# A change to a kernel

A Trainium2 kernel in raw Bass. Each change is traced through the code before it is run; then its result is given, and at the end why.

## The inputs

From the reference program:

~~~python
kernel_name = 'mk_seq_postln_d1_jaxref_r4_f91004'
_drawn_inputs = setup_inputs
def setup_inputs(seed: int=0):
    np.random.seed(seed)
    _w = jnp.asarray
    def _L0_attn_setup():
        import jax, jax.numpy as jnp
        import numpy as np
        B_SZ, L, D, N, R = (2, 512, 512, 128, 128)
        key = jax.random.key(seed)
        ks = jax.random.split(key, 8)
        s = lambda k, shape: jax.random.normal(k, shape, jnp.float32) * 0.02
        return {'x': jax.random.normal(ks[0], (B_SZ, L, D), jnp.float32), 'norm_w': jnp.ones((D,), jnp.float32), 'select_proj_w': s(ks[1], (D, D)), 'select_proj_b': jnp.zeros((D,), jnp.float32), 'select_gate': jnp.ones((D,), jnp.float32), 'x_proj_w': s(ks[2], (R + 2 * N, D)), 'dt_proj_w': s(ks[3], (D, R)), 'dt_proj_b': jnp.zeros((D,), jnp.float32), 'A_log': s(ks[4], (D, N)), 'D_param': jnp.ones((D,), jnp.float32), 'out_proj_w': s(ks[5], (D, D))}
    _L0_attn_in = _L0_attn_setup()
    def _L0_ffn_setup():
        import jax, jax.numpy as jnp
        import numpy as np
        DIM_IN = 512
        DIM_HIDDEN = 2048
        key = jax.random.key(seed)
        k_x, k_g, k_u, k_d = jax.random.split(key, 4)
        s_in = 1.0 / np.sqrt(DIM_IN)
        s_hid = 1.0 / np.sqrt(DIM_HIDDEN)
        x = jax.random.normal(k_x, (4, 512, DIM_IN), dtype=jnp.float32)
        w_gate = jax.random.uniform(k_g, (DIM_HIDDEN, DIM_IN), jnp.float32, -s_in, s_in)
        w_up = jax.random.uniform(k_u, (DIM_HIDDEN, DIM_IN), jnp.float32, -s_in, s_in)
        w_down = jax.random.uniform(k_d, (DIM_IN, DIM_HIDDEN), jnp.float32, -s_hid, s_hid)
        return {'x': x, 'w_gate': w_gate, 'w_up': w_up, 'w_down': w_down}
    _L0_ffn_in = _L0_ffn_setup()
    _d = {'L0_attn_x': _L0_attn_in['x'], 'L0_attn_norm_w': _L0_attn_in['norm_w'], 'L0_attn_select_proj_w': _L0_attn_in['select_proj_w'], 'L0_attn_select_proj_b': _L0_attn_in['select_proj_b'], 'L0_attn_select_gate': _L0_attn_in['select_gate'], 'L0_attn_x_proj_w': _L0_attn_in['x_proj_w'], 'L0_attn_dt_proj_w': _L0_attn_in['dt_proj_w'], 'L0_attn_dt_proj_b': _L0_attn_in['dt_proj_b'], 'L0_attn_A_log': _L0_attn_in['A_log'], 'L0_attn_D_param': _L0_attn_in['D_param'], 'L0_attn_out_proj_w': _L0_attn_in['out_proj_w'], 'L0_ffn_w_gate': _L0_ffn_in['w_gate'], 'L0_ffn_w_up': _L0_ffn_in['w_up'], 'L0_ffn_w_down': _L0_ffn_in['w_down']}
    _x0 = _d['L0_attn_x']
    _d['L0_attn_x'] = jax.random.normal(jax.random.fold_in(jax.random.key(seed), 1), (2, 1024, 512), dtype=_x0.dtype)
    del _x0
    return _d
def setup_inputs(seed=0):
    import zlib
    import numpy as np
    out = dict(_drawn_inputs(seed))
    spreads = {'L0_attn_norm_w': (1.0, 0.2),
     'L0_attn_select_proj_b': (0.0, 0.8),
     'L0_attn_select_gate': (1.0, 0.6),
     'L0_attn_dt_proj_b': (0.0, 0.8),
     'L0_attn_D_param': (1.0, 0.2)}
    factors = {'L0_attn_dt_proj_w': 8.0, 'L0_attn_A_log': 38.692}
    for name, (base, spread) in spreads.items():
        noise = np.random.default_rng([zlib.crc32(name.encode()), seed]).standard_normal(out[name].shape)
        drawn = base * np.exp(spread * noise) if base else spread * noise
        out[name] = jnp.asarray(drawn.astype(out[name].dtype))
    for name, factor in factors.items():
        out[name] = (out[name] * factor).astype(out[name].dtype)
    return out
~~~

## The kernel

This version passes the check below. Parts that the changes do not touch are left out, as marked.

~~~python
from contextlib import ExitStack
import concourse.bass as bass
from concourse import mybir
BATCH, SEQ, D, N, R, HID = 2, 1024, 512, 128, 128, 2048
P = 128
KB = D // P
TB = 128
CHUNKS = SEQ // TB
TC = BATCH * TB
TOK = BATCH * SEQ
HB = HID // P
XP = R + 2 * N
NV = 4
G = 4
GP = P // G
BS = 4
PAIR = 2
COLS = BATCH * BS * GP
BLOCKS = SEQ // BS
TILES_P = KB // PAIR * BLOCKS
PER_CHUNK = TB // BS
A_RING = 4
CS = 8
# ... lines 24 to 32 stand in the diff
SLOTS = 2
HB_RING = 4
TILES_14 = 3
TILES_IN_A = 16
def exp_slot(q):
    return max(4 * q - 8 * (A_RING - 1), 2 * (q - 2))
EXP_AT = {exp_slot(q): q for q in range(2, TILES_P)}
P_AT = {exp_slot(q) - (2 if exp_slot(q) > 2 * (q - 2) else 0): q for q in range(2, TILES_P)}
DEXP_AHEAD = 8
EMPTIED_BY = {"ms": "root", "sel": "gate", "xp": "xpc", "dtp": "pre", "ut": "utc", "yt": "ymc", "outp": "ln1",
              "vt": "vtc", "gu": "act", "down": "dnc", "back": "ln2"}
PARTS = {"sel": 2, "outp": 2, "gu": 2, "down": 4}
AHEAD = ("ms", "sel", "xp", "dtp", "ut")
# ... lines 46 to 52 stand in the diff
        yield from [("sel", 2 * j, 3), ("sel", 2 * j + 1, 4), ("gate", j, 1)]
    yield "mask", 0, 1
    yield "mask", 1, 3
    for j in range(2):
        yield "xs", j, 0
# ... lines 58 to 64 stand in the diff
UNITS = CHUNKS + 1
def halves(x):
# ... lines 67 to 73 stand in the diff
    for w in ws:
# ... lines 75 to 90 stand in the diff
    yield "rest", 0, 2 * wide
# ... lines 92 to 116 stand in the diff
        if first and slot < emptied:
            thread[0] = emptied
            continue
        if first:
            place = slot
            for s, _, g in stages:
                if s == EMPTIED_BY[stage]:
# ... lines 124 to 129 stand in the diff
            while taken.get(group, 0) + columns > 4 * P:
                group += 1
            taken[group] = taken.get(group, 0) + columns
            plan.setdefault(GROUP * group, []).append((stage, x, j))
            thread[0] = thread[0] if star else GROUP * (group + 1)
        else:
            plan.setdefault(slot, []).append((stage, x, j))
# ... lines 137 to 142 left out
def build(nc, xT, x_rows, vecs, d_row, sel_wT, xproj_wT, dt_wT, out_wT, A_log, gu_w, down_w, out_rows):
# ... lines 144 to 146 left out
    ctx = ExitStack()
    with ctx:
        def sb(name, shape):
            return ctx.enter_context(nc.sbuf_tensor(name, shape, f32))
        def ps(name, shape):
            return ctx.enter_context(nc.psum_tensor(name, shape, f32))
# ... lines 153 to 159 stand in the diff
        half = sb("half", [P, 1])
        eps_rms = sb("eps_rms", [P, 1])
        eps_ln = sb("eps_ln", [P, 1])
        vec = sb("vec", [P, NV, KB])
        half_gate = sb("half_gate", [P, KB])
        half_gate_bias = sb("half_gate_bias", [P, KB])
# ... lines 166 to 172 left out
        BCt = [sb(f"BCt{i}", [P, 2, TC]) for i in range(2)]
        dexp = sb("dexp", [P, E_RING, PAIR * BATCH, BS, GP])
        a = sb("a", [P, A_RING, BATCH, BS, D])
        u_bc = sb("u_bc", [P, U_RING, BATCH * D])
# ... lines 177 to 179 left out
        pre = sb("pre", [P, 2, TC])
        t_both = sb("t_both", [P, 2, 2, TC])
        t_exp, t_one = t_both[:, 0, :, :], t_both[:, 1, :, :]
        ut_sb = [t.rearrange("p k t -> p (k t)") for t in (t_exp, t_one)]
        rstd = sb("rstd", [P, TC])
        xp_out = rstd
# ... lines 186 to 192 stand in the diff
        sg = sb("sg", [P, HB_RING, TC])
        up = sb("up", [P, HB_RING, TC])
        w_ring = sb("w_ring", [P, W_RING, WT])
        flat_U = U[:, :, :].rearrange("p k t -> p (k t)")
        flat_sel = w_sel[:, :, :].rearrange("p k m -> p (k m)")
        flat_xp = w_xp[:, :, :].rearrange("p k m -> p (k m)")
# ... lines 199 to 202 left out
        def v(x, w):
            return flat_U[:, D:] if x == LAST else v_all[:, w, :]
        def ymodT(x, w):
            return w_dt[:, :] if x == LAST else ymodT_all[:, w, :]
        def squares(x):
            if x == LAST:
                return pre[:, :, :].rearrange("p k t -> p (k t)")
            return gated_all[:, KB:KB + 2, :, :].rearrange("p b w t -> p (b w t)")
# ... lines 211 to 226 left out
        def tile_of(x, j):
            if x == LAST:
                return tiles_14[j % TILES_14]
            if x > LAST:
                flat = a[:, :, :, :, :].rearrange("p i b t d -> p (i b t d)")
                return flat[:, j % TILES_IN_A * WT:(j % TILES_IN_A + 1) * WT]
            return w_ring[:, (TILES * x + j) % W_RING, :]
        def loaded(x, j):
            if x == LAST:
                return d_w14[j % TILES_14], 16 * (j // TILES_14 + 1)
            if x > LAST:
                return d_w15[j % TILES_IN_A], 16 * (j // TILES_IN_A + 1)
            return d_w[(TILES * x + j) % W_RING], 16 * ((TILES * x + j) // W_RING + 1)
# ... lines 240 to 243 left out
        m_ps = banks[:, G:G + BATCH, :]
# ... lines 245 to 247 left out
        d_vec, d_skips, d_wsel, d_wxp, d_wdt, d_alog, d_wout = (
            sem(s) for s in ("d_vec", "d_skips", "d_wsel", "d_wxp", "d_wdt", "d_alog", "d_wout"))
        d_x, d_us = sem("d_x"), sem("d_us")
        d_out = [sem(f"d_out{i}") for i in range(2)]
        d_xt = [sem(f"d_xt{i}") for i in range(2)]
        d_u = [sem(f"d_u{i}") for i in range(U_RING)]
        d_w = [sem(f"d_w{i}") for i in range(W_RING)]
        d_w14 = [sem(f"d_w14_{i}") for i in range(TILES_14)]
        d_w15 = [sem(f"d_w15_{i}") for i in range(TILES_IN_A)]
# ... lines 257 to 270 stand in the diff
        turns, norms = {}, {}
        for c in range(-1, CHUNKS + 1):
            if c == CHUNKS:
                first_tail = len(turns)
            for slot in sorted(plans[c]):
                for stage, x, j in plans[c][slot]:
# ... lines 277 to 283 left out
        def bank(stage, x, j):
            turn = turns[stage, x, j]
            if turn < first_scan:
                return banks_before[turn % len(banks_before)]
            if turn >= first_tail:
                return banks_behind[(turn - first_tail) % len(banks_behind)]
            return work
        def free(stage, x, j):
            turn = turns[stage, x, j]
            if turn < first_scan:
                return turn - len(banks_before) + 1
            if turn >= first_tail:
                return max(first_tail, turn - len(banks_behind) + 1)
# ... lines 297 to 302 stand in the diff
            e.dma_start(w_sel[:, :, :], sel_wT.rearrange("(k p) m -> p k m", p=P)).then_inc(d_wsel, 16)
            e.dma_start(w_xp[:, :, :], xproj_wT.rearrange("(k p) m -> p k m", p=P)).then_inc(d_wxp, 16)
            e.dma_start(w_dt[:, :], dt_wT).then_inc(d_wdt, 16)
            e.dma_start(w_out[:, :, :], out_wT.rearrange("(k p) m -> p k m", p=P)).then_inc(d_wout, 16)
            e.dma_start(d_skip[:, :], d_row.partition_broadcast(P)).then_inc(d_skips, 16)
            def x_window(x, w):
                if x == LAST:
                    e.wait_ge(s_ut, BATCH * CHUNKS)
                elif x:
                    e.wait_ge(s_outp, 2 * min(x, LAST) - 1 + w)
                e.dma_start(x_tok(x, w), x_rows[window_of(x, w)]).then_inc(d_xt[w], 16)
            for t in range(SEQ):
                c, slot = t // TB, t % U_RING
                if t % TB == 0:
                    e.wait_ge(d_us, 16 * BATCH * (c + 1))
                if t >= U_RING:
                    e.wait_ge(s_h, BATCH * (t - U_RING + 1))
                e.dma_start(u_bc[:, slot, :], u_scratch[t, :, :].rearrange("b d -> (b d)").partition_broadcast(P)
                            ).then_inc(d_u[slot], 16)
                if t % TB == TB - 16:
                    for w in halves(c if c < LAST else LAST + 1):
# ... lines 324 to 329 stand in the diff
            T, both = dt[x % 2], slice(2 * j, 2 * j + 2)
            n = 2 * x + j
            if stage == "xn":
                e.wait_ge(s_rms, x + 1)
                e.wait_ge(s_xw, KB * x + 2 * (j + 1))
                e.tensor_tensor(U[:, both, :], U[:, both, :], rstd[:, :].unsqueeze(1).to_broadcast([P, 2, TC]), ALU.mult
                                ).then_inc(s_xn, 1)
            elif stage == "xs":
                e.wait_ge(s_mask, n + 1)
                e.wait_ge(s_sel, 2 * (x + 1))
                e.tensor_tensor(U[:, both, :], U[:, both, :], T[:, both, :], ALU.mult).then_inc(s_xs, 1)
            elif stage == "c1":
                e.wait_ge(s_soft, 5 * (n + 1))
                e.tensor_tensor(t_exp, t_exp, t_one, ALU.subtract).then_inc(s_c1, 1)
            elif stage == "c2":
                e.wait_ge(s_c1, n + 1)
                e.tensor_tensor(T[:, both, :], T[:, both, :], t_exp, ALU.add).then_inc(s_c2, 1)
            elif stage == "c3":
                e.wait_ge(s_c2, n + 1)
                e.wait_ge(s_relu, n + 1)
                e.tensor_tensor(T[:, both, :], T[:, both, :], pre[:, :, :], ALU.add).then_inc(s_dt, 1)
# ... lines 351 to 377 left out
        def gpsimd(e):
# ... lines 379 to 391 left out
            def diagonals(q):
                blk, half_d = q // 2, q % 2
                c, first = blk // PER_CHUNK, BS * (blk % PER_CHUNK)
                if blk % PER_CHUNK == 0:
                    e.wait_ge(s_dt, 2 * c + half_d + 1)
                if q >= E_RING:
                    e.wait_ge(s_p, q - E_RING + 1)
                by_step = dt[c % 2][:, PAIR * half_d:PAIR * (half_d + 1), :].rearrange("p k (b t) -> p (k b) t", b=BATCH)
                shape = [P, PAIR * BATCH, BS, GP]
                e.tensor_tensor(dexp[:, q % E_RING, :, :, :],
                                spread[:, :].unsqueeze(1).unsqueeze(1).to_broadcast(shape),
                                by_step[:, :, first:first + BS].unsqueeze(3).to_broadcast(shape), ALU.mult
                                ).then_inc(s_dexp, 1)
            for q in range(DEXP_AHEAD):
                diagonals(q)
            for t in range(SEQ):
                c = t // TB
                if t % 2 == 0:
                    if t // 2 + DEXP_AHEAD < TILES_P:
                        e.wait_ge(s_m, BATCH * (t + 1))
                        diagonals(t // 2 + DEXP_AHEAD)
                else:
                    for slot in range(SLOTS * (t % TB - 1), SLOTS * (t % TB + 1)):
                        for stage, x, j in plans[c].get(slot, ()):
                            if stage in PIECES:
                                e.wait_ge(s_m, BATCH * (t + 1))
# ... lines 418 to 424 stand in the diff
            e.memset(eps_rms[:, :], 1e-6).then_inc(s_const, 1)
            e.memset(eps_ln[:, :], 1e-5).then_inc(s_const, 1)
            e.wait_ge(d_vec, 16)
            e.tensor_scalar(half_gate[:, :], sel_g, 0.5, None, ALU.mult).then_inc(s_gates, 1)
            e.wait_ge(s_gates, 1)
            e.tensor_tensor(half_gate_bias[:, :], half_gate[:, :], sel_b, ALU.mult).then_inc(s_gates, 1)
# ... lines 431 to 433 left out
            e.wait_ge(s_work, first_scan)
            e.wait_ge(s_zero, 2)
            for t in range(SEQ):
                c, blk, s, tl = t // TB, t // BS, t % BS, t % TB
                if s == 0:
                    e.wait_ge(s_exp, 2 * (blk + 1))
                for b in range(BATCH):
                    if t:
                        e.wait_ge(s_h, BATCH * (t - 1) + b + 1)
                    e.tensor_tensor(m_ps[:, b, :], a[:, blk % A_RING, b, s, :],
                                    h[:, (t - 1) % H_RING, b * D:(b + 1) * D], ALU.mult).then_inc(s_m, 1)
                e.wait_ge(d_u[t % U_RING], 16 * (t // U_RING + 1))
                if t >= H_RING:
# ... lines 447 to 458 stand in the diff
        def scalar(e):
            def log_table():
                e.preload_act_table_set("natural_log_exp_and_others")
            def before(x, stage, j):
                T = dt[x % 2]
                both = slice(2 * j, 2 * j + 2)
                if stage == "x_in":
                    if x:
# ... lines 467 to 478 stand in the diff
                    for k in range(KB):
                        e.activation(U[:, k, :], U[:, k, :], ACT.Copy, scale=norm_w[:, k:k + 1]).then_inc(s_xw, 1)
                elif stage == "root":
                    log_table()
                    e.wait_ge(s_ms, x + 1)
                    if x == 0:
                        e.wait_ge(s_const, 6)
                    else:
                        e.wait_ge(s_dtp, 2 * x)
                    e.activation(rstd[:, :], bank("ms", x, 0)[:, 0:TC], ACT.Ln, bias=eps_rms[:, :]).then_inc(s_work, 1)
                    e.wait_ge(s_work, emptied("ms", x, 0))
                    e.activation(rstd[:, :], rstd[:, :], ACT.Exp, scale=-0.5).then_inc(s_rms, 1)
                elif stage == "gate":
# ... lines 492 to 494 left out
                    for k in (2 * j, 2 * j + 1):
                        last = e.activation(T[:, k, :], bank("sel", x, j)[:, k % 2 * TC:(k % 2 + 1) * TC], ACT.Tanh,
                                            bias=half_gate_bias[:, k:k + 1], scale=half_gate[:, k:k + 1])
                    last.then_inc(s_work, 1)
                elif stage == "mask":
                    e.wait_ge(s_work, emptied("sel", x, j))
                    e.activation(T[:, both, :], T[:, both, :], ACT.Identity, bias=half[:, :], scale=0.5
                                 ).then_inc(s_mask, 1)
                elif stage == "xpc":
                    e.wait_ge(s_xp, 3 * x + j + 1)
                    if j < 2:
                        if x >= 2:
                            e.wait_ge(*((s_cz, TB // CS * (x - 1)) if j else (s_h, BATCH * TB * (x - 1))))
                        dst = BCt[x % 2][:, j, :]
                    else:
                        e.wait_ge(s_xn, 2 * (x + 1))
                        dst = xp_out[:, :]
                    e.activation(dst, bank("xp", x, j)[:, 0:TC], ACT.Copy).then_inc(s_work, 1)
                elif stage == "pre":
                    e.wait_ge(s_dtp, 2 * x + j + 1)
                    if 2 * x + j:
                        e.wait_ge(s_dt, 2 * x + j)
                    for i in range(2):
                        last = e.activation(pre[:, i, :], bank("dtp", x, j)[:, i * TC:(i + 1) * TC], ACT.Identity,
# ... lines 519 to 542 stand in the diff
                        e.wait_ge(s_u, 2 * (x + 1))
# ... lines 544 to 594 stand in the diff
                        e.wait_ge(s_dtp, 2 * CHUNKS)
                    elif x and j == halves(x)[0]:
                        e.wait_ge(s_down, 4 * KB * min(x, LAST))
                    e.activation(ymodT(x, j), bank("yt", x, j), ACT.Copy).then_inc(s_work, 1)
                elif stage == "ln1":
# ... lines 600 to 606 stand in the diff
                        e.wait_ge(s_xp, 3 * CHUNKS)
                    elif x and j == halves(x)[0]:
                        e.wait_ge(s_back, 2 * min(x, LAST))
                    e.activation(vT_of(x, j), bank("vt", x, j).rearrange("p (k t) -> p k t", k=KB), ACT.Copy
                                 ).then_inc(s_work, 1)
                elif stage == "act":
                    n, cols = HB * x + j, columns_of(x)
                    src = bank("gu", x, j)
                    gate, ring = sg[:, n % HB_RING, 0:cols], n % HB_RING
                    e.wait_ge(s_gu, n + 1)
                    if n >= HB_RING:
                        e.wait_ge(s_gated, (n - HB_RING) // 2 + 1)
                    if x == LAST and j == 0:
                        e.wait_ge(s_sel, 2 * CHUNKS)
                    e.activation(gate, src[:, 0:cols], ACT.Tanh, scale=0.5).then_inc(s_th, 1)
                    e.activation(hidden(x, j), src[:, 0:cols], ACT.Copy)
                    e.activation(up[:, ring, 0:cols], src[:, TC:TC + cols], ACT.Copy).then_inc(s_work, 1)
                    e.wait_ge(s_th, n + 1)
                    e.activation(gate, gate, ACT.Identity, bias=half[:, :], scale=0.5).then_inc(s_sg, 1)
                elif stage == "dnc":
                    e.wait_ge(s_down, 4 * (KB * x + j + 1))
# ... lines 628 to 640 stand in the diff
                start = GP - 1 + width * (blk % CZ_RING)
                e.activation(cz[:, start:start + width].rearrange("p (b t z) -> p b t z", b=BATCH, z=GP)[:, :, :, 0],
                             BCt[c % 2][:, 1, :].rearrange("p (b t) -> p b t", b=BATCH)[:, :, first:first + CS], ACT.Copy
                             ).then_inc(s_cz, 1)
            def exponents(q, src):
                blk = q // 2
                e.wait_ge(s_p, q + 1)
                if blk >= A_RING:
                    e.wait_ge(s_m, BATCH * BS * (blk - A_RING + 1))
# ... lines 650 to 655 stand in the diff
                    e.wait_ge(s_ya, w - 1)
                for half_d in range(2):
                    part = slice(half_d * PAIR * P, (half_d + 1) * PAIR * P)
                    last = e.activation(y_sb[:, w % 2, part].rearrange("p (i g j) -> p g i j", i=PAIR, g=G),
                                        y_ps[:, part].rearrange("p (g i j) -> p g i j", i=PAIR, g=G), ACT.Copy)
                last.then_inc(s_ycp, 1)
            log_table()
            for slot in sorted(plans[-1]):
                for stage, x, j in plans[-1][slot]:
                    before(x, stage, j)
                    if stage == "x_in":
                        e.wait_ge(d_alog, 16)
# ... lines 668 to 689 stand in the diff
            window(WINDOWS - 1)
            for slot in sorted(plans[CHUNKS]):
                for stage, x, j in plans[CHUNKS][slot]:
                    behind(x, stage, j)
        def tensor(e):
            def product(dst, pairs):
                for i, (w, x) in enumerate(pairs):
                    last = e.matmul(dst, w, x, start=i == 0, stop=i == len(pairs) - 1)
                return last
            def take(stage, x, j):
                count = free(stage, x, j)
                if count > 0:
                    e.wait_ge(s_work, count)
                return bank(stage, x, j)
            def before(x, stage, j):
                T = dt[x % 2]
                if stage == "ms":
                    dst = take(stage, x, j)
# ... lines 708 to 714 stand in the diff
                        e.wait_ge(d_wsel, 16)
                    e.wait_ge(s_xn, 2 * (x + 1))
                    last = product(dst[:, j % 2 * TC:(j % 2 + 1) * TC],
                                   [(w_sel[:, k, j * P:(j + 1) * P], U[:, k, :]) for k in range(KB)])
                    if j % 2:
                        last.then_inc(s_sel, 1)
                elif stage == "xp":
                    dst = take(stage, x, j)
                    if x == 0 and j == 0:
                        e.wait_ge(d_wxp, 16)
                    e.wait_ge(s_xs, 2 * (x + 1))
                    m = (1, 2, 0)[j]
                    product(dst[:, 0:TC], [(w_xp[:, k, m * P:(m + 1) * P], U[:, k, :]) for k in range(KB)]
                            ).then_inc(s_xp, 1)
                elif stage == "dtp":
                    dst = take(stage, x, j)
                    if x == 0 and j == 0:
                        e.wait_ge(d_wdt, 16)
                    e.wait_ge(s_work, emptied("xp", x, 2))
# ... lines 734 to 738 left out
                elif stage == "ut":
                    dst = take(stage, x, j)
# ... lines 741 to 748 left out
            def behind(x, stage, j):
                cols = columns_of(x)
                if stage == "yt":
                    dst = take(stage, x, j)
                    e.wait_ge(s_ya, window_of(x, j) + 1)
# ... lines 754 to 756 left out
                    last.then_inc(s_yt, 1)
                elif stage == "outp":
                    w, second = j // 2, j % 2
                    dst = (bank if second else take)(stage, x, w)
                    if x == 0 and j == 0:
                        e.wait_ge(d_wout, 16)
                    e.wait_ge(s_work, emptied("yt", x, w))
                    if second:
                        e.wait_ge(d_xt[w], 16 * (min(x, LAST) + 1))
                        for k in (2, 3):
                            e.matmul(dst, ymodT(x, w)[:, k * P:(k + 1) * P], w_out[:, k, :], start=False, stop=False)
                        e.matmul(dst, ident[:, :], x_tok(x, w), start=False, stop=True).then_inc(s_outp, 1)
                    else:
                        for k in (0, 1):
# ... lines 771 to 777 stand in the diff
                    last.then_inc(s_vt, 1)
                elif stage == "gu":
                    hb, g = j // 2, j % 2
                    gu = tile_of(x, hb).rearrange("p (g k m) -> p g k m", g=2, k=KB)
                    dst = (bank if g else take)(stage, x, hb)
                    if j == 0:
                        e.wait_ge(s_work, emptied("vt", x, halves(x)[-1]))
                    if g == 0:
                        e.wait_ge(*loaded(x, hb))
                    last = product(dst[:, g * TC:g * TC + cols], [(gu[:, g, k, :], vT(x)[:, k, :]) for k in range(KB)])
                    if g:
                        last.then_inc(s_gu, 1)
                elif stage == "down":
                    m, part, sub = j // 4, j % 4 // 2, j % 2
                    tile = tile_of(x, HB + 2 * m + part).rearrange("p (b m) -> p b m", b=HB // 2)
                    dst = (bank if j % 4 else take)(stage, x, m)[:, 0:cols]
                    if sub == 0:
                        e.wait_ge(*loaded(x, HB + 2 * m + part))
                    for i in range(HB // 4):
                        hb = part * (HB // 2) + sub * (HB // 4) + i
                        if m == 0:
                            e.wait_ge(s_gated, HB // 2 * x + hb // 2 + 1)
# ... lines 800 to 802 left out
                elif stage == "back":
                    dst = take(stage, x, j)
# ... lines 805 to 811 left out
            def exponents(q, dst):
# ... lines 813 to 815 left out
                for i in range(PAIR):
                    for g in range(G):
                        rows = slice(g * GP, (g + 1) * GP)
# ... lines 819 to 865 left out
def kernel(L0_attn_x, L0_attn_norm_w, L0_attn_select_proj_w, L0_attn_select_proj_b, L0_attn_select_gate,
# ... lines 867 to 871 left out
    def T(w):
# ... lines 873 to 899 left out
    rows = r.results[0]["out_rows"].reshape(WINDOWS, 2, BATCH, GP, D).transpose(2, 0, 3, 1, 4)
    return np.ascontiguousarray(rows).reshape(BATCH, SEQ, D)
~~~

## The check

Each version is built for the chip and then run in the instruction-level simulator with its race detector on. The run must end, and the outputs must be finite and agree with the reference within bounds. A version can fail by a data race, a semaphore race, a deadlock, NaN or inf, wrong values, a read of memory that it has not written, or a refusal by the build. The simulator fills memory that was never written with NaN and refuses most reads of bytes that still belong to an earlier tile.

## Change 1, to the kernel above

~~~diff
--- before.py
+++ after.py
@@ -24,9 +24,10 @@
 WIN = 2 * GP
 WINDOWS = SEQ // WIN
 H_RING = 6
-U_RING = 5
-E_RING = 4
-CZ_RING = 3
+U_RING = 6
+Z_AHEAD = 2
+E_RING = 3
+CZ_RING = 2
 W_RING = 2
 WT = 2 * KB * P
 TILES = HB + 2 * KB
@@ -46,7 +47,7 @@
 PIECES = ("xn", "xs", "c1", "c2", "c3", "c4", "xd", "ya", "gm", "gp")
 GROUP = 2 * SLOTS
 def stages_before():
-    yield from [("x_in", 0, 6), ("sq", 0, 4), ("ms", 0, 4), ("root", 0, 4)]
+    yield from [("x_in", 0, 6), ("sq", 0, 2), ("sq", 1, 2), ("ms", 0, 4), ("root", 0, 4)]
     for j in range(2):
         yield "xn", j, 0
     for j in range(2):
@@ -58,7 +59,7 @@
     for m in range(3):
         yield from [("xp", m, 4), ("xpc", m, 1)]
     for j in range(2):
-        yield from [("dtp", j, 3), ("pre", j, 1), ("soft", j, 7), ("c1", j, 0), ("c2", j, 0), ("c3", j, 0), ("c4", j, 0)]
+        yield from [("dtp", j, 3), ("pre", j, 2), ("soft", 3 * j, 2), ("soft", 3 * j + 1, 3), ("soft", 3 * j + 2, 2), ("c1", j, 0), ("c2", j, 0), ("c3", j, 0), ("c4", j, 0)]
     for b in range(BATCH):
         yield from [("ut", b, 3), ("utc", b, 1)]
 LAST = CHUNKS - 1
@@ -67,7 +68,7 @@
     return (0, 1) if x < LAST else (x - LAST,)
 def stages_behind(x):
     both, ws, wide = x < LAST, halves(x), int(x < LAST - 1)
-    ahead = W_RING if both else (TILES_14 if x == LAST else HB)
+    ahead = W_RING if both else TILES_14
     if x <= LAST:
         for j in range(ahead):
             yield "tile", j, 0
@@ -75,16 +76,13 @@
         yield from [("xd", w, 0), ("ya", w, 0)] if w == ws[0] else [("xd*", w, 0), ("ya*", w, 0)]
     for w in ws:
         yield from [("yt", w, 2 + wide), ("ymc", w, 2)]
-        if x == UNITS - 1:
-            for j in range(TILES_IN_A - TILES_IN_A // A_RING, HB):
-                yield "tile", j, 0
-        yield from [("outp", 2 * w, 3), ("outp", 2 * w + 1, 3 + wide), ("ln1", w, 2 * w if both else 4)]
+        yield from [("outp", 2 * w, 3), ("outp", 2 * w + 1, 3 + wide), ("ln1", w, 2), ("ln1b", w, 2 * w if both else 2)]
     for w in ws:
         yield from [("vt", w, 3), ("vtc", w, 2)]
     first, second = (2, 2 + wide) if both else (0, 2)
     for hb in range(HB):
         yield from [("gu", 2 * hb, first), ("gu", 2 * hb + 1, second), ("act", hb, 1)]
-        if hb + ahead < TILES:
+        if hb + ahead < TILES and x <= LAST:
             yield "tile", hb + ahead, 0
         if hb % 2:
             yield from [("gm*", hb // 2, 0), ("gp*", hb // 2, 0)]
@@ -92,25 +90,25 @@
     for m in range(KB):
         for q in range(4):
             yield "down", 4 * m + q, (2 + q % 2 * wide if both else 1)
-            if q % 2 and HB + ahead + 2 * m + q // 2 < TILES:
+            if q % 2 and HB + ahead + 2 * m + q // 2 < TILES and x <= LAST:
                 yield "tile", HB + ahead + 2 * m + q // 2, 0
         yield "dnc", m, 1
     for w in ws:
-        yield from [("back", w, 3 + wide), ("ln2", w, 1 + wide)]
+        yield from [("back", w, 3 + wide), ("ln2", w, 1 + wide), ("ln2b", w, 0)]
 def timetable(c):
     plan = {}
     threads = []
     if c < LAST:
-        threads.append([0, c + 1, list(stages_before())])
+        threads.append([0, c + 1, list(stages_before()), 0])
     if c == LAST:
-        threads.append([2 * SLOTS * GP + 4, LAST, list(stages_behind(LAST))])
+        threads.append([2 * SLOTS * GP + 4, LAST, list(stages_behind(LAST)), 0])
     if c > 0:
         x = c - 1 if c < CHUNKS else LAST + 1
-        threads.append([0, x, list(stages_behind(x))])
+        threads.append([0, x, list(stages_behind(x)), 0])
     emptied, taken = 0, {}
     while threads:
-        thread = min(threads, key=lambda t: t[0])
-        slot, x, stages = thread
+        thread = min(threads, key=lambda t: (t[0], t[3]))
+        slot, x, stages, _ = thread
         stage, j, gap = stages[0]
         stage, star = stage.rstrip("*"), stage.endswith("*")
         first = stage in EMPTIED_BY and j % PARTS.get(stage, 1) == 0
@@ -124,6 +122,7 @@
                     break
                 place += g
             emptied = place + 1
+            thread[3] = emptied
         if stage in PIECES:
             group = -(-slot // GROUP)
             columns = 2 * P if stage in ("gm", "gp") and x >= LAST else 4 * P
@@ -153,7 +152,7 @@
         def sem(name):
             return ctx.enter_context(nc.semaphore(name))
         ident = sb("ident", [P, P])
-        mean_mat = sb("mean_mat", [P, P])
+        mean_col = sb("mean_col", [P, 1])
         spread = sb("spread", [P, GP])
         one = sb("one", [P, 1])
         minus_one = sb("minus_one", [P, 1])
@@ -186,7 +185,7 @@
         y_sb = sb("y_sb", [P, 2, D])
         x_tok_all = sb("x_tok", [P, 2, D])
         v_all = sb("v", [P, 2, D])
-        stat = sb("stat", [P, 8])
+        stat = sb("stat", [P, 2, 5])
         vT_all = sb("vT", [P, KB, 2, P])
         gated_all = sb("gated", [P, HB, 2, P])
         ymodT_all = gated_all[:, 0:KB, :, :].rearrange("p (w b) x t -> p w (b x t)", w=2)
@@ -257,14 +256,14 @@
         s_const, s_ident, s_zero, s_spread, s_gates, s_A = (
             sem(s) for s in ("s_const", "s_ident", "s_zero", "s_spread", "s_gates", "s_A"))
         s_work = sem("s_work")
-        s_dexp, s_p, s_exp, s_cz, s_m, s_h, s_y, s_ycp = (
-            sem(s) for s in ("s_dexp", "s_p", "s_exp", "s_cz", "s_m", "s_h", "s_y", "s_ycp"))
+        s_dexp, s_p, s_exp, s_cz, s_z, s_m, s_h, s_y, s_ycp = (
+            sem(s) for s in ("s_dexp", "s_p", "s_exp", "s_cz", "s_z", "s_m", "s_h", "s_y", "s_ycp"))
         s_sq, s_xw, s_ms, s_rms, s_xn, s_sel, s_mask, s_xs, s_xp, s_dtp = (
             sem(s) for s in ("s_sq", "s_xw", "s_ms", "s_rms", "s_xn", "s_sel", "s_mask", "s_xs", "s_xp", "s_dtp"))
         s_soft, s_relu, s_c1, s_c2, s_dt, s_u, s_ut = (
             sem(s) for s in ("s_soft", "s_relu", "s_c1", "s_c2", "s_dt", "s_u", "s_ut"))
-        s_xd, s_ya, s_yt, s_outp, s_ln, s_vt, s_gu, s_th, s_sg, s_gm, s_gated, s_down, s_back = (
-            sem(s) for s in ("s_xd", "s_ya", "s_yt", "s_outp", "s_ln", "s_vt", "s_gu", "s_th", "s_sg", "s_gm",
+        s_xd, s_ya, s_yt, s_outp, s_ln_a, s_ln_b, s_vt, s_gu, s_th, s_sg, s_gm, s_gated, s_down, s_back = (
+            sem(s) for s in ("s_xd", "s_ya", "s_yt", "s_outp", "s_ln_a", "s_ln_b", "s_vt", "s_gu", "s_th", "s_sg", "s_gm",
                              "s_gated", "s_down", "s_back"))
         norm_w, sel_b, sel_g, dt_b = (vec[:, i, :] for i in range(NV))
         plans = {c: timetable(c) for c in range(-1, CHUNKS + 1)}
@@ -297,6 +296,15 @@
             return turn
         def emptied(stage, x, j):
             return turns[stage, x, j] + 1
+        def place_free(e, x, j, ahead):
+            gone = j - ahead
+            if gone < HB:
+                e.wait_ge(s_gu, HB * x + gone + 1)
+            else:
+                e.wait_ge(s_down, 4 * KB * x + 2 * (gone - HB) + 2)
+        def weights(e, x, j):
+            src = gu_w[j] if j < HB else down_w[(j - HB) // 2, (j - HB) % 2]
+            e.dma_start(tile_of(x, j), src).then_inc(loaded(x, j)[0], 16)
         def sync(e):
             e.dma_start(A[:, :, :], A_log.rearrange("(k p) n -> p k n", p=P)).then_inc(d_alog, 16)
             e.dma_start(vec[:, :, :], vecs).then_inc(d_vec, 16)
@@ -324,6 +332,12 @@
                         x_window(c if c < LAST else LAST + 1, w)
                 if t == LAST * TB + 16:
                     x_window(LAST, 0)
+            for j in range(TILES):
+                if j < TILES_IN_A:
+                    e.wait_ge(s_m, BATCH * BS * (BLOCKS - A_RING + j // (TILES_IN_A // A_RING) + 1))
+                else:
+                    place_free(e, LAST + 1, j, TILES_IN_A)
+                weights(e, LAST + 1, j)
             for w in range(2):
                 e.wait_ge(d_out[w], 16 * CHUNKS)
         def piece_before(e, x, stage, j):
@@ -418,7 +432,7 @@
                             piece_before(e, x, stage, j)
                             piece_behind(e, x, stage, j)
         def vector(e):
-            e.memset(mean_mat[:, :], 1.0 / D).then_inc(s_const, 1)
+            e.memset(mean_col[:, :], 1.0 / D).then_inc(s_const, 1)
             e.memset(one[:, :], 1.0).then_inc(s_const, 1)
             e.memset(minus_one[:, :], -1.0).then_inc(s_const, 1)
             e.memset(half[:, :], 0.5).then_inc(s_const, 1)
@@ -447,12 +461,12 @@
                     e.wait_ge(s_y, t - H_RING + 1)
                 if tl == 0:
                     e.wait_ge(s_work, emptied("xp", c, 0))
-                for b in range(BATCH):
-                    e.wait_ge(s_m, BATCH * t + b + 1)
-                    part = slice(b * D, (b + 1) * D)
-                    e.scalar_tensor_tensor(h[:, t % H_RING, part], u_bc[:, t % U_RING, part],
-                                           BCt[c % 2][:, 0, b * TB + tl:b * TB + tl + 1], m_ps[:, b, :], ALU.mult, ALU.add
-                                           ).then_inc(s_h, 1)
+                e.wait_ge(s_m, BATCH * t + 1)
+                e.scalar_tensor_tensor(h[:, t % H_RING, 0:D], u_bc[:, t % U_RING, 0:D], BCt[c % 2][:, 0, tl:tl + 1],
+                                       m_ps[:, 0, :], ALU.mult, ALU.add).then_inc(s_h, 1)
+                e.wait_ge(s_m, BATCH * t + 2)
+                e.wait_ge(s_z, t + 1)
+                e.tensor_tensor(h[:, t % H_RING, D:], m_ps[:, 1, :], u_bc[:, t % U_RING, D:], ALU.add).then_inc(s_h, 1)
             for slot in sorted(plans[CHUNKS]):
                 for stage, x, j in plans[CHUNKS][slot]:
                     piece_behind(e, x, stage, j)
@@ -467,12 +481,13 @@
                         e.wait_ge(s_ut, BATCH * x)
                     e.dma_start(U[:, :, :], xT[:, x * TC:(x + 1) * TC].rearrange("(k p) t -> p k t", p=P)
                                 ).then_inc(d_x, 16)
-                elif stage == "sq":
+                elif stage == "sq" and j == 0:
                     e.wait_ge(d_x, 16 * (x + 1))
                     if x >= 2:
                         e.wait_ge(s_dexp, 2 * PER_CHUNK * (x - 1))
                         e.wait_ge(s_u, 2 * (x - 1))
                     e.activation(T[:, :, :], U[:, :, :], ACT.Square).then_inc(s_sq, 1)
+                elif stage == "sq":
                     e.wait_ge(s_sq, x + 1)
                     if x == 0:
                         e.wait_ge(d_vec, 16)
@@ -519,24 +534,30 @@
                                             bias=dt_b[:, 2 * j + i:2 * j + i + 1])
                     last.then_inc(s_work, 1)
                 elif stage == "soft":
-                    n = 5 * (2 * x + j)
-                    log_table()
-                    e.wait_ge(s_work, emptied("dtp", x, j))
-                    if 2 * x + j:
-                        e.wait_ge(s_c2, 2 * x + j)
-                    if x and j == 0:
-                        e.wait_ge(d_us, 16 * BATCH * x)
-                    e.activation(t_exp, pre[:, :, :], ACT.Abs).then_inc(s_soft, 1)
-                    e.wait_ge(s_soft, n + 1)
-                    e.activation(pre[:, :, :], pre[:, :, :], ACT.Relu).then_inc(s_relu, 1)
-                    e.activation(t_exp, t_exp, ACT.Exp, scale=-1.0).then_inc(s_soft, 1)
-                    e.wait_ge(s_soft, n + 2)
-                    if j == 0:
-                        e.wait_ge(s_xs, 2 * (x + 1))
-                    e.activation(T[:, both, :], t_exp, ACT.Ln, bias=one[:, :]).then_inc(s_soft, 1)
-                    e.activation(t_one, t_exp, ACT.Identity, bias=one[:, :]).then_inc(s_soft, 1)
-                    e.wait_ge(s_soft, n + 4)
-                    e.activation(t_one, t_one, ACT.Identity, bias=minus_one[:, :]).then_inc(s_soft, 1)
+                    half_d, part = j // 3, j % 3
+                    both = slice(2 * half_d, 2 * half_d + 2)
+                    n = 5 * (2 * x + half_d)
+                    if part == 0:
+                        e.wait_ge(s_work, emptied("dtp", x, half_d))
+                        if 2 * x + half_d:
+                            e.wait_ge(s_c2, 2 * x + half_d)
+                        if x and half_d == 0:
+                            e.wait_ge(d_us, 16 * BATCH * x)
+                        e.activation(t_exp, pre[:, :, :], ACT.Abs).then_inc(s_soft, 1)
+                        e.wait_ge(s_soft, n + 1)
+                        e.activation(pre[:, :, :], pre[:, :, :], ACT.Relu).then_inc(s_relu, 1)
+                    elif part == 1:
+                        log_table()
+                        e.activation(t_exp, t_exp, ACT.Exp, scale=-1.0).then_inc(s_soft, 1)
+                        e.wait_ge(s_soft, n + 2)
+                        if half_d == 0:
+                            e.wait_ge(s_xs, 2 * (x + 1))
+                        e.activation(T[:, both, :], t_exp, ACT.Ln, bias=one[:, :]).then_inc(s_soft, 1)
+                    else:
+                        e.wait_ge(s_soft, n + 3)
+                        e.activation(t_one, t_exp, ACT.Identity, bias=one[:, :]).then_inc(s_soft, 1)
+                        e.wait_ge(s_soft, n + 4)
+                        e.activation(t_one, t_one, ACT.Identity, bias=minus_one[:, :]).then_inc(s_soft, 1)
                 elif stage == "utc":
                     e.wait_ge(s_ut, BATCH * x + j + 1)
                     if j == 0:
@@ -544,51 +565,41 @@
                     e.activation(ut_sb[j], bank("ut", x, j), ACT.Copy).then_inc(s_work, 1)
                     e.wait_ge(s_work, emptied("ut", x, j))
                     e.dma_start(u_scratch[x * TB:(x + 1) * TB, j, :], ut_sb[j]).then_inc(d_us, 16)
-            def layer_norm(src, turn, x, w, n):
-                rows = v(x, w)
-                e.activation(rows, src, ACT.Identity, accum_out=stat[:, 0:1]).then_inc(s_work, 1)
+            def center(src, turn, x, w, n):
+                rows, st = v(x, w), stat[:, n % 2, :]
+                e.activation(rows, src, ACT.Identity, accum_out=st[:, 0:1]).then_inc(s_work, 1)
                 e.wait_ge(s_work, turn)
-                e.activation(stat[:, 1:2], stat[:, 0:1], ACT.Copy, scale=-1.0 / D).then_inc(s_ln, 1)
-                e.wait_ge(s_ln, 6 * n + 1)
-                e.activation(rows, rows, ACT.Identity, bias=stat[:, 1:2]).then_inc(s_ln, 1)
-                e.wait_ge(s_ln, 6 * n + 2)
-                e.activation(squares(x), rows, ACT.Square, accum_out=stat[:, 2:3]).then_inc(s_ln, 1)
+                e.activation(st[:, 1:2], st[:, 0:1], ACT.Copy, scale=-1.0 / D).then_inc(s_ln_a, 1)
+                e.wait_ge(s_ln_a, 3 * n + 1)
+                e.activation(rows, rows, ACT.Identity, bias=st[:, 1:2]).then_inc(s_ln_a, 1)
+                e.wait_ge(s_ln_a, 3 * n + 2)
+                e.activation(squares(x), rows, ACT.Square, accum_out=st[:, 2:3]).then_inc(s_ln_a, 1)
+            def normalize(x, w, n):
+                rows, st = v(x, w), stat[:, n % 2, :]
                 log_table()
-                e.wait_ge(s_ln, 6 * n + 3)
-                e.activation(stat[:, 3:4], stat[:, 2:3], ACT.Ln, scale=1.0 / D, bias=eps_ln[:, :]).then_inc(s_ln, 1)
-                e.wait_ge(s_ln, 6 * n + 4)
-                e.activation(stat[:, 4:5], stat[:, 3:4], ACT.Exp, scale=-0.5).then_inc(s_ln, 1)
-                e.wait_ge(s_ln, 6 * n + 5)
-                e.activation(rows, rows, ACT.Copy, scale=stat[:, 4:5]).then_inc(s_ln, 1)
-            def place_free(x, j, ahead):
-                gone = j - ahead
-                if gone < HB:
-                    e.wait_ge(s_gu, HB * x + gone + 1)
-                else:
-                    e.wait_ge(s_down, 4 * KB * x + 2 * (gone - HB) + 2)
+                e.wait_ge(s_ln_a, 3 * n + 3)
+                e.activation(st[:, 3:4], st[:, 2:3], ACT.Ln, scale=1.0 / D, bias=eps_ln[:, :]).then_inc(s_ln_b, 1)
+                e.wait_ge(s_ln_b, 3 * n + 1)
+                e.activation(st[:, 4:5], st[:, 3:4], ACT.Exp, scale=-0.5).then_inc(s_ln_b, 1)
+                e.wait_ge(s_ln_b, 3 * n + 2)
+                e.activation(rows, rows, ACT.Copy, scale=st[:, 4:5]).then_inc(s_ln_b, 1)
             def behind(x, stage, j):
                 if stage == "tile":
                     if x < LAST:
                         if j >= W_RING:
-                            place_free(x, j, W_RING)
+                            place_free(e, x, j, W_RING)
                         elif x:
-                            place_free(x - 1, TILES + j, W_RING)
-                    elif x == LAST:
-                        if j == 0:
-                            e.wait_ge(s_xp, 3 * CHUNKS)
-                        elif j == 1:
-                            e.wait_ge(s_dexp, 2 * PER_CHUNK * LAST)
-                            e.wait_ge(s_u, 2 * LAST)
-                        elif j == 2:
-                            e.wait_ge(d_us, 16 * BATCH * CHUNKS)
-                        else:
-                            place_free(x, j, TILES_14)
-                    elif j < TILES_IN_A:
-                        e.wait_ge(s_m, BATCH * BS * (BLOCKS - A_RING + j // (TILES_IN_A // A_RING) + 1))
+                            place_free(e, x - 1, TILES + j, W_RING)
+                    elif j == 0:
+                        e.wait_ge(s_xp, 3 * CHUNKS)
+                    elif j == 1:
+                        e.wait_ge(s_dexp, 2 * PER_CHUNK * LAST)
+                        e.wait_ge(s_u, 2 * LAST)
+                    elif j == 2:
+                        e.wait_ge(d_us, 16 * BATCH * CHUNKS)
                     else:
-                        place_free(x, j, TILES_IN_A)
-                    src = gu_w[j] if j < HB else down_w[(j - HB) // 2, (j - HB) % 2]
-                    e.dma_start(tile_of(x, j), src).then_inc(loaded(x, j)[0], 16)
+                        place_free(e, x, j, TILES_14)
+                    weights(e, x, j)
                 elif stage == "ymc":
                     e.wait_ge(s_yt, window_of(x, j) + 1)
                     if x == LAST:
@@ -600,7 +611,9 @@
                     e.wait_ge(s_outp, window_of(x, j) + 1)
                     if x == LAST:
                         e.wait_ge(s_dt, 2 * CHUNKS)
-                    layer_norm(bank("outp", x, j), emptied("outp", x, j), x, j, norms[stage, x, j])
+                    center(bank("outp", x, j), emptied("outp", x, j), x, j, norms["ln1", x, j])
+                elif stage == "ln1b":
+                    normalize(x, j, norms["ln1", x, j])
                 elif stage == "vtc":
                     e.wait_ge(s_vt, window_of(x, j) + 1)
                     if x == LAST:
@@ -628,13 +641,15 @@
                     e.activation(vT(x)[:, j, :], bank("down", x, j)[:, 0:columns_of(x)], ACT.Copy).then_inc(s_work, 1)
                 elif stage == "ln2":
                     e.wait_ge(s_back, window_of(x, j) + 1)
-                    layer_norm(bank("back", x, j), emptied("back", x, j), x, j, norms[stage, x, j])
-                    e.wait_ge(s_ln, 6 * (norms[stage, x, j] + 1))
+                    center(bank("back", x, j), emptied("back", x, j), x, j, norms["ln2", x, j])
+                elif stage == "ln2b":
+                    normalize(x, j, norms["ln2", x, j])
+                    e.wait_ge(s_ln_b, 3 * (norms["ln2", x, j] + 1))
                     e.dma_start(out_rows[window_of(x, j)], v(x, j)).then_inc(d_out[j], 16)
             def columns(blk):
                 c, first = CS * blk // TB, CS * blk % TB
                 if first == 0:
-                    e.wait_ge(s_work, emptied("xp", c, 0))
+                    e.wait_ge(s_work, emptied("xp", c, 1))
                 if blk >= CZ_RING:
                     e.wait_ge(s_y, CS * (blk - CZ_RING + 1))
                 width = GP * BATCH * CS
@@ -650,6 +665,13 @@
                 dst = a[:, blk % A_RING, :, :, q % 2 * PAIR * P:(q % 2 + 1) * PAIR * P]
                 e.activation(dst.rearrange("p b t (x j) -> p x (b t) j", j=GP),
                              src.rearrange("p g (i r j) -> p (g i) r j", i=PAIR, j=GP), ACT.Exp, scale=-1.0).then_inc(s_exp, 1)
+            def scaled(t):
+                c, tl = t // TB, t % TB
+                if tl == 0:
+                    e.wait_ge(s_work, emptied("xp", c, 0))
+                e.wait_ge(d_u[t % U_RING], 16 * (t // U_RING + 1))
+                row = u_bc[:, t % U_RING, D:]
+                e.activation(row, row, ACT.Copy, scale=BCt[c % 2][:, 0, TB + tl:TB + tl + 1]).then_inc(s_z, 1)
             def window(w):
                 e.wait_ge(s_y, WIN * (w + 1))
                 if w >= 2:
@@ -668,22 +690,21 @@
                         e.activation(A[:, :, :], A[:, :, :], ACT.Exp).then_inc(s_A, 1)
             e.wait_ge(s_zero, 1)
             columns(0)
-            columns(1)
             for q in range(2):
                 exponents(q, (p_ps, banks[:, G:, :])[q])
+            for t in range(Z_AHEAD):
+                scaled(t)
             for t in range(SEQ):
                 c = t // TB
                 if t >= WIN and t % WIN == 2:
                     window(t // WIN - 1)
-                if t % CS == 5 and t // CS + 2 < SEQ // CS:
-                    columns(t // CS + 2)
-                if t % BS == 1 and t > SEQ - BS * A_RING + BS:
-                    gone = t // BS - (BLOCKS - A_RING) - 1
-                    for j in range(TILES_IN_A // A_RING):
-                        behind(LAST + 1, "tile", gone * (TILES_IN_A // A_RING) + j)
+                if t % CS == 4 and t // CS + 1 < SEQ // CS:
+                    columns(t // CS + 1)
                 for i in range(SLOTS):
                     if SLOTS * t + i in EXP_AT:
                         exponents(EXP_AT[SLOTS * t + i], p_ps)
+                    if i == 0 and t + Z_AHEAD < SEQ:
+                        scaled(t + Z_AHEAD)
                     for stage, x, j in plans[c].get(SLOTS * (t % TB) + i, ()):
                         behind(x, stage, j)
                         before(x, stage, j)
@@ -708,7 +729,7 @@
                     if x == 0:
                         e.wait_ge(s_const, 6)
                     e.wait_ge(s_sq, x + 1)
-                    product(dst[:, 0:TC], [(mean_mat[:, :], T[:, k, :]) for k in range(KB)]).then_inc(s_ms, 1)
+                    product(dst[:, 0:TC], [(mean_col[:, :].to_broadcast([P, P]), T[:, k, :]) for k in range(KB)]).then_inc(s_ms, 1)
                 elif stage == "sel":
                     dst = (bank if j % 2 else take)(stage, x, j // 2)
                     if x == 0 and j == 0:
@@ -771,7 +792,7 @@
                             e.matmul(dst, ymodT(x, w)[:, k * P:(k + 1) * P], w_out[:, k, :], start=k == 0, stop=False)
                 elif stage == "vt":
                     dst = take(stage, x, j)
-                    e.wait_ge(s_ln, 6 * (norms["ln1", x, j] + 1))
+                    e.wait_ge(s_ln_b, 3 * (norms["ln1", x, j] + 1))
                     for k in range(KB):
                         last = e.matmul(dst[:, k * P:(k + 1) * P], v(x, j)[:, k * P:(k + 1) * P], ident[:, :], start=True,
                                         stop=True)
~~~

### Trace

1. Hunks, in order.
 - Constants: U_RING 5→6, E_RING 4→3, CZ_RING 3→2, new Z_AHEAD=2.
 - Stage lists: `sq` and `soft` split, `pre` gap 2, `ln1b`/`ln2b` added. Unit 8 yields no `tile`.
 - Timetable: tie-break field `thread[3]`.
 - Buffers: `mean_mat` becomes `mean_col` [P,1]; `stat` becomes [P,2,5].
 - Semaphores: `s_z` added; `s_ln` becomes `s_ln_a` and `s_ln_b`.
 - Sync: issues unit 8's weight tiles after the u loop.
 - Vector: batch 1 of h becomes a `tensor_tensor` on a pre-scaled `u_bc`.
 - Scalar: `scaled`, `center`, `normalize`, and `columns` moved one block ahead.
 - PE: `ms` uses a broadcast weight; `vt` waits on `s_ln_b`.

2. Space. `u_bc` grows 1024×4 = 4096 B. `dexp` loses 4·4·32·4 = 2048 B, and `cz` loses about one slot of 32·2·8·4 = 2048 B if sized by CZ_RING (declaration left out). `mean_col` saves 508 B and `stat` adds 8 B. The net is about −500 B, so it fits.

3. Is `scaled` ordered against all users of its row?
 - It waits `d_u[t % U_RING]` for 16*(t//6+1) and writes the D: half in place. Vector waits `s_z` ≥ t+1 before reading that half; batch 0 reads the other half.
 - The reload of the slot waits `s_h` ≥ 2(t−5), which is both h increments of step t−6. The second of those follows `s_z`, so no later increment can meet an earlier `d_u` wait.
 - The scale column `BCt[c%2][:,0,TB+tl]` waits `emptied("xp", c, 0)`, where j=0 is m=1, copied to row 0. Its overwrite waits `s_h` for the whole chunk x−2, hence all its `scaled` reads.
 - The new `tensor_tensor` has one PSUM and one SBUF input, which the Trainium skill's PSUM page allows (at most one PSUM tensor input for VectorE). Ordered and legal.

4. Can `scaled` deadlock at a chunk boundary? At t=126, slot 252, scalar runs `scaled(128)` before that slot's stages. It needs u row 128, so sync needs `d_us` ≥ 64, so both `utc` of the next chunk must stand before slot 252.
 - Chunk 0, no second thread: xn at groups 5 and 6, sel 28–43, xp 56–70, dtp 71, c1–c4 in groups 21–24, dtp1 at 100, c4 in group 31, ut 128, last utc at 135.
 - Chunks 1–6, by hand with bank and piece contention: ms 12, sel 30 and 46, xs groups 15 and 16, xp 70, 81, 92, dtp0 103, pre 106, soft 108–113, c1 group 29, c2 32, c3 35, c4 38. Then dtp1 161, soft 166–171, c1 45, c2 48, c3 49, c4 50, ut0 207, ut1 222, utc 225.
 - 225 < 252, so the load can be met. The behind thread there ends with back1 at 243 and ln2b at 249 (taking `rest` as a gap of 2), below 256.

5. Chunk 7 has units 6 and 7 together. Unit 6's gu runs from 44 to 124. Unit 7 starts at 132: yt 142, outp 154, ln1 160, ln1b 162, vt 170, first gu 178, later gu from 185 to 230, downs to 250, back 250, ln2 253, ln2b 254. All are below 256, so no stage is dropped.

6. Does the split norm keep its counts? `s_ln_a` rises 3 per `center` and `s_ln_b` 3 per `normalize`, so waits 3n+k need both to run in n order.
 - `outp` and `back` hold the bank until `ln1`/`ln2`, so the next norm starts at least 3 slots after that slot plus one, while the `b` half follows by at most 2. In chunk 7: ln1 160, ln1b 162, ln2 177, ln2b 178. The order holds.
 - `stat[:, n % 2]`: `normalize` n precedes `center` n+1, and `wait_ge(s_ln_b, 3 * n + 1)` covers all earlier norms before column 4 is rewritten. The Square's read of `rows` is covered by `s_ln_a` ≥ 3n+3 before `normalize` rewrites them.
 - `vt` waits 3(n+1) on `s_ln_b`, the final Copy. The waits on `d_out` before v is reused are not in the printed lines, and neither is changed by a printed line.

7. `soft` split. Part 0: Abs, wait n+1, Relu in place. Part 1: Exp (n+2), wait, Ln (n+3). Part 2 waits n+3, then n+4. c1 waits 5(n+1). Stages of the other thread may fall between parts, but before unit 7 they do not touch `pre` or `t_both`; unit 7's use of `pre` waits `s_dt` ≥ 16. `log_table()` now sits directly before Exp/Ln, and Abs, Relu and Identity are simple functions. The split `sq` waits `s_sq` ≥ x+1 before scaling U in place, so it closes.

8. E_RING=3 with eight diagonals ahead. Initial q=7 needs `s_p` ≥ 5, so P of q=4, at PE slot 4. Gpsimd pieces in chunk 0 start at slot 20, so PE needs nothing from gpsimd except earlier diagonals.
 - Mid-run, at gpsimd step t, q=t/2+8 needs P of t/2+5, at slot 2t−6, tick t−3. PE needs `dexp` q at tick 2q−13, and it is made at 2q−16.
 - For t=0, q=8 needs P 5 at tick 3, which m and h of steps 0–2 can reach without gpsimd pieces. No cycle.

9. CZ_RING=2. `columns(k+1)` at t=8k+4 waits `s_y` ≥ 8k, steps through 8k−1, all behind scalar's tick. PE first needs that block at step 8k+8. The row read is C, and the wait is now `emptied("xp", c, 1)`, the copy that writes `BCt[:, 1]`. In chunks 1–6 that xpc stands at slot 85, long before slot 248 (t=124). The new wait is the correct one, and it is met.

10. Scalar–gpsimd cycles through `s_z`. A piece in group g runs at t=2g+1 and needs m(t), so h(t−1), so `scaled(t−1)`, issued at scalar tick t−3, slot 4g−4. The non-starred consumers start at 4(g+1) or later. Unit 7's last gm/gp fit group 58 together (256+256 columns), t=117, needing `scaled(116)` at tick 114. PE's wait in `down` begins at slot 230, and scalar waits for that last gm/gp only in slot 234, after `scaled(119)`. Passable.

11. Sync tiles. j<16 wait `s_m` ≥ 8(252+j//4+1): all m of block 252+j//4, which used ring slot j//4, 4096 floats = four tiles. j=16..23 wait `s_gu` ≥ 128+j−15, the last read of tile j−16. Sync has already issued every u row by then, so the scan cannot wait on it.

12. `mean_col[:, :].to_broadcast([P, P])` is a stationary operand with column step 0 and its partitions from dim 0. The Trainium skill puts fast weight load's column step between −1,023 and 1,024, and excludes fp32 from it; it states no ban on step 0. The six `s_const` increments remain six, and `ms` at x=0 waits for them before reading `mean_col`. The values are the same 1/D.

13. No fault was found. The riskiest new access is the in-place `scaled` write, closed by `wait_ge(s_z, t + 1)` and sync's `s_h` wait. Its boundary dependence is met at slot 225 against 252. The residual risk lies in left-out lines and in the step-0 weight. Forecast: it passes.

Verdict before the run: it passes the check (chance of passing: 85 in 100).

### Result

The version passed the check. It also gave the right result on a Trainium2 chip.

## Why change 1 passed

A near version deadlocked:

~~~text
DeadlockException: Deadlock detected!
simulate(): machine quiescent with 17 timeline(s) still parked — deadlock:
  core 0 I-20359: parked on SemWait { wait: SyncWait { sync_type: semaphore, id: 151, ant_name: Some("s_z"), wait_mode: sem_ge_imm, wait_value: Some(1024), wait_reg: None }, receive_overhead_ns: 7 }
  core 0 I-2172: parked on SemWait { wait: SyncWait { sync_type: semaphore, id: 180, ant_name: Some("s_gu"), wait_mode: sem_ge_imm, wait_value: Some(129), wait_reg: None }, receive_overhead_ns: 0 }
[cut]
~~~

From that version to this one:

~~~diff
--- before.py
+++ after.py
@@ -100,14 +100,14 @@
     threads = []
     if c < LAST:
-        threads.append([0, c + 1, list(stages_before())])
+        threads.append([0, c + 1, list(stages_before()), 0])
     if c == LAST:
-        threads.append([2 * SLOTS * GP + 4, LAST, list(stages_behind(LAST))])
+        threads.append([2 * SLOTS * GP + 4, LAST, list(stages_behind(LAST)), 0])
     if c > 0:
         x = c - 1 if c < CHUNKS else LAST + 1
-        threads.append([0, x, list(stages_behind(x))])
+        threads.append([0, x, list(stages_behind(x)), 0])
     emptied, taken = 0, {}
     while threads:
-        thread = min(threads, key=lambda t: t[0])
-        slot, x, stages = thread
+        thread = min(threads, key=lambda t: (t[0], t[3]))
+        slot, x, stages, _ = thread
         stage, j, gap = stages[0]
         stage, star = stage.rstrip("*"), stage.endswith("*")
@@ -123,4 +123,5 @@
                 place += g
             emptied = place + 1
+            thread[3] = emptied
         if stage in PIECES:
             group = -(-slot // GROUP)
~~~

The likeliest place to break is chunk 7, where units 6 and 7 share one bank. The deciding rule comes from the code: scalar and PE each follow the plan in slot order, and `e.wait_ge(s_back, window_of(x, j) + 1)` counts windows in order.

Recounting, unit 6's back for half 1 and unit 7's second gu pair both stand at slot 181. `thread[3] = emptied` with the key `(t[0], t[3])` gives that tie to unit 6 (178 against 181), so its ln2 is at 184 and unit 7's ln2 at 253.

Without the tie-break, `min` takes unit 7, first in the list, at every tie. Its ln2 lands at 249 and unit 6's back at 250. That ln2 waits for 15 on `s_back`, taking `window_of` (left out) as 2x+w, while only 14 can arrive. PE's missing back waits for the bank that this ln2 empties: a cycle.

The message fits. `scaled(1022)` is issued at slot 248 and `scaled(1023)` would be at 250, so a scalar stop at 249 parks vector on `s_z` at 1024. Sync's wait for 129 on `s_gu` is unit 8's tile 16, a consequence. The cut message does not name the scalar instruction, so that link is likely.

The trace in hindsight. The forecast was right. Step 5 decided it: recounted, its first gu 178, later gu from 185 to 230, back 250 and ln2 253 all hold, but it checked only that slots stay below 256 and never that unit 6's back for half 1 precedes unit 7's. Steps 2 and 6 rested partly on left-out lines: the `cz` size and the `d_out` waits. Step 4's gap of 2 for `rest` is printed, as `yield "rest", 0, 2 * wide`. Step 4's chunk 1 to 6 slots were not recounted in full. The result settles the step-0 `mean_col` weight, in the simulator and by the chip run. Step 13 named the `scaled` write as riskiest, while the near fault lay in the timetable.

To carry over. When two threads of a static timetable share one bank and wait on in-order counts, resolve each tie by hand and check that a later unit's stage never precedes the earlier unit's stage whose increment it counts.
